# A change to a kernel

A Trainium2 kernel in raw Bass. Each change is traced through the code before it is run; then its result is given, and at the end why.

## The inputs

The reference program's inputs, by name, type and shape:

~~~text
x: float32 [3125, 256]
src: int32 [50000]
dst: int32 [50000]
edge_type_8: int32 [50000]
edge_weight: float32 [50000]
L0_gnn_weight: float32 [256, 256]
L0_gnn_bias: float32 [256]
L1_gnn_weight: float32 [8, 256, 256]
L1_gnn_bias: float32 [256]
~~~

## The kernel

This version passes the check below. Parts that the changes do not touch are left out, as marked.

~~~python
import concourse.bass as bass
from concourse import mybir
from contextlib import ExitStack
def gnn_kernel(nc, x, src, dst, etype, ew, w0, b0, w1, b1, out):
    f32, i32 = mybir.dt.float32, mybir.dt.int32
    bf16, f16, f32r = mybir.dt.bfloat16, mybir.dt.float16, mybir.dt.float32r
    ALU = mybir.AluOpType
    ACT = mybir.ActivationFunctionType
    AX = mybir.AxisListType
    ds = bass.ds
    P = 128
    N, D = x.shape
    E = src.shape[0]
    R = w1.shape[0]
    KC = D // P
    NB = -(-N // P)
    NFULL = N // P
    NREST = N - NFULL * P
    NP = NB * P
    EP = 125
    EC = E // EP
    T = -(-E // P) + NB
    U = 16
    AHEAD = 8
    TI = T // U
    CI = EC // U
    assert EP * EC == E and TI * U == T and CI * U == EC and CI == NB and TI == CI + 1
    TU = 5
    assert NB % TU == 0 and D == KC * P and P == 128
    SR = 8
    G = 4
    U0 = 2 * G
    STEPS0 = NB + 1
    EC0 = STEPS0 * U0
    SCAT0 = (EC - EC0) // U0
    EC1 = 19 * U
    HALF = NB // 2 + 1
    SCAT1 = (EC - EC1) // U0
    assert (SCAT0 + STEPS0) * U0 == EC and SCAT1 * U0 + EC1 == EC
    LAG = 4
    FR = 2
    SPLIT = EC1 // U + 1
    RF = 4
    NSF = (5, 2)
    EPS = 1e-5
    KEY_LOW = 16
    table0 = nc.dram_tensor("table0", [NP, D], f32, kind="Internal").ap()
    table1 = nc.dram_tensor("table1", [R * NP, D], f32, kind="Internal").ap()
    tables = (table0, table1)
    scattered = [nc.dram_tensor(f"scattered{i}", [P * T, 2 - i], f32, kind="Internal").ap() for i in range(2)]
    ctx = ExitStack()
    with ctx:
        def sb(name, shape, dt=f32):
            return ctx.enter_context(nc.sbuf_tensor(name, shape, dt))
        at = {}
        def sb_under(name, shape, dt=f32):
            at[name] = nc.sbuf_base
            return sb(name, shape, dt)
        def sb_over(under, name, shape, dt):
            return nc.alloc_sbuf_tensor_at(name, shape, dt, offset=at[under])
        def sem(name):
            return ctx.enter_context(nc.semaphore(name))
# ... lines 63 to 67 left out
        before = sb("before", [P, P])
# ... lines 69 to 81 left out
        rstd = sb("rstd", [P, NB])
        shift = sb("shift", [P, NB])
        bn6 = sb("bn6", [P, NB, 6])
        eps_t = sb("eps_t", [P, 1])
        h_ring = sb("h_ring", [P, TU, D])
        hT_ring = sb_under("hT_ring", [P, TU, KC, P])
        hT_hi = sb_over("hT_ring", "hT_hi", [P, TU, KC, P], f32r)
        edge_mem = sb_under("edge_mem", [P, KC * R * D])
        w1_hi = sb_over("edge_mem", "w1_hi", [P, KC, R, D], f32r)
        edge_mem = edge_mem[0:EP, 0:9 * EC].rearrange("p (a c) -> p a c", a=9)
        src_i, dst_i, type_i, tmp_i = (edge_mem[:, k, :].bitcast(i32) for k in range(4))
        ew_f, tmp_f, key_lo = (edge_mem[:, 4 + k, :] for k in range(3))
        pos_t = [edge_mem[:, 7 + k, :] for k in range(2)]
        ew16, ew16_0 = (sb(f"ew16_{i}", [EP, EC0], bf16) for i in range(2))
        ew_part = [sb(f"ew_part{i}", [EP, EC0]) for i in (1, 2)]
        row_f = sb("row_f", [EP, EC])
        bucket = sb("bucket", [EP, EC], f16)
        hi16 = [sb(f"hi16_{i}", [EP, EC], f16) for i in range(2)]
        lo16 = [sb(f"lo16_{i}", [EP, EC], f16) for i in range(2)]
        pos_p = [sb(f"pos_p{i}", [EP, EC], f16) for i in range(2)]
        mask_mem = sb_under("mask_mem", [P, NB * EC], bf16)
        mask = mask_mem[0:EP, :].rearrange("p (b c) -> p b c", b=NB)
        w1_sb = mask_mem[:, 0:2 * KC * R * D].bitcast(f32).rearrange("p (k r d) -> p k r d", k=KC, r=R)
        w1_lo = sb_over("mask_mem", "w1_lo", [P, KC, R, D], f32r)
        scan = sb("scan", [P, P * 80])
        scan3 = scan[0:EP, 0:NB * EC].rearrange("p (b c) -> p b c", b=NB)
        stage1 = scan[:, 0:TU * R * D].rearrange("p (u r d) -> p u r d", u=TU, r=R)
        row_tot = sb("row_tot", [EP, NB])
# ... lines 110 to 119 left out
        hT_lo = sb_over("oh_t", "hT_lo", [P, TU, KC, P], f32r)
        oh_p = sb("oh_p", [EP, FR, P, G], f16)
        idx = [sb(f"idx{i}", [P, T], i32) for i in range(2)]
        local = [sb(f"local{i}", [P, T]) for i in range(2)]
        ew_s = sb("ew_s", [P, T])
        idx_ring = sb("idx_ring", [P, U], i32)
        rows = sb("rows", [P, U, D])
        oh_f = [sb(f"oh_f{k}", [EP, FR, P, G], f16)[:, :, :, :] for k in range(2)] + [
            rows[0:EP, 2 * k:2 * k + 2, :].bitcast(bf16).rearrange("p (r u) d -> p r (u d)", r=FR)
            .rearrange("p r (m g) -> p r m g", g=G) for k in range(3)]
        back = rows[:, 8:12, :].rearrange("p u d -> p (u d)")[:, 0:2 * T].rearrange("p (t k) -> p t k", k=2)
        stage0 = rows[:, 12, :]
        back1 = rows[:, 0:2, :].rearrange("p u d -> p (u d)")[:, 0:T]
        pay1 = row_f[:, 0:EC - EC1]
        place1 = row_f[:, EC - EC1:2 * (EC - EC1)].bitcast(i32)
        key_hold = mask_mem[:, 2 * KC * R * D:2 * KC * R * D + 2 * T].bitcast(f32)
        spare = hT_ring[0:EP, 1:TU, :, :].rearrange("p u k m -> p (u k m)")
        pay = spare[:, 0:2 * (EC - EC0)].rearrange("p (c k) -> p c k", k=2)
        place = spare[:, 2 * (EC - EC0):3 * (EC - EC0)].bitcast(i32)
        pay_ring = sb("pay_ring", [EP, U0, 2])
        place_ring = sb("place_ring", [EP, U0], i32)
        oh_m = sb("oh_m", [P, U, P])
        free0 = oh_m[:, :, :].rearrange("p u m -> p (u m)")
        bank = [ctx.enter_context(nc.psum_tensor(f"bank{i}", [P, 512], f32)) for i in range(8)]
        TB = (0, 1, 6, 7)
        assert TU == len(TB) + 1
        def transposed(u):
            return bank[TB[u % len(TB)]][:, 0:D].rearrange("p (k n) -> p k n", k=KC)
        def table_bank(g):
            return bank[2 + g]
        bank_h0 = bank[5][:, 0:D].rearrange("p (k n) -> p k n", k=KC)
        RANK = bank[7]
        def message_bank(u):
            return bank[2 + u // 2 % 4][:, u % 2 * D:(u % 2 + 1) * D]
        RING = 8
# ... lines 155 to 163 left out
        s_dve = sem("s_dve")
# ... lines 165 to 171 left out
        s_rowtot = [sem(f"s_rowtot{i}") for i in range(2)]
        s_total = [sem(f"s_total{i}") for i in range(2)]
        s_colend = [sem(f"s_colend{i}") for i in range(2)]
        s_colcum = [sem(f"s_colcum{i}") for i in range(2)]
        s_ended = [sem(f"s_ended{i}") for i in range(2)]
        s_tilerow = [sem(f"s_tilerow{i}") for i in range(2)]
        s_ohp = sem("s_ohp")
        s_ewpart = sem("s_ewpart")
        s_sortready = sem("s_sortready")
        s_ewready = sem("s_ewready")
        s_sortfree = sem("s_sortfree")
        s_sorted = [sem(f"s_sorted{i}") for i in range(2)]
        s_decoded = [sem(f"s_decoded{i}") for i in range(2)]
        s_stats = [sem(f"s_stats{i}") for i in range(2)]
        s_std = [sem(f"s_std{i}") for i in range(2)]
        s_norm = [sem(f"s_norm{i}") for i in range(2)]
        s_h = [sem(f"s_h{i}") for i in range(2)]
        s_tp = [sem(f"s_tp{i}") for i in range(2)]
        s_hT = [sem(f"s_hT{i}") for i in range(2)]
        s_hlo = sem("s_hlo")
        s_whi = sem("s_whi")
        s_wlo = sem("s_wlo")
# ... lines 194 to 216 left out
        def _(sp):
            def edges(a):
                return a.rearrange("(p c) -> p c", p=EP)
# ... lines 220 to 236 left out
            with sp.Fori(0, NB) as b:
                sp.wait_ge(s_staged[0], b + 1)
                sp.dma_start(table0[ds(b * P, P), :], stage0).then_inc(s_stored0, 16)
            for u in range(U0):
                sp.wait_ge(s_scat[u], 16 * SCAT0)
            sp.dma_start(back, scattered[0].rearrange("(p t) k -> p t k", p=P)).then_inc(s_back[0], 16)
            sp.wait_ge(s_place, 1)
            for k in range(KC):
# ... lines 245 to 260 left out
        def _(pool):
# ... lines 262 to 270 left out
            def scatter_columns(layer, i, first):
# ... lines 272 to 274 left out
                for u in range(U0):
                    if u % G == 0:
# ... lines 277 to 280 left out
                        nc.gpsimd.tensor_copy(place_ring[:, u:u + G],
                                              places[:, ds(i * U0 + u, G)]).then_inc(s_payring, 1)
                        pool.wait_ge(s_payring, i * (U0 // G) + (u // G + 1 + layer * SCAT0 * (U0 // G)))
                        pool.nop(nofuse=True)
                    pool.indirect_dma_start(
                        out=scattered[layer][:, :],
                        out_offset=bass.IndirectOffsetOnAxis(ap=place_ring[:, u:u + 1], axis=0),
                        in_=pay_ring[:, u, 0:width], in_offset=None).then_inc(s_scat[u], 16)
            pool.wait_ge(s_zeroed, 32)
            pool.wait_ge(s_pay, 1)
# ... lines 291 to 293 left out
            for layer in range(2):
# ... lines 295 to 306 left out
                with pool.Fori(0, TI) as i:
                    for u in range(U):
                        if u % RF == 0:
                            pool.wait_ge(s_idx, i * (U // RF) + (u // RF + layer * (T // RF) + 1))
                            pool.nop(nofuse=True)
                        pool.indirect_dma_start(
# ... lines 313 to 316 left out
        def _(act):
            steps = [0]
            def step(ins):
                steps[0] += 1
                ins.then_inc(s_act, 1)
                act.wait_ge(s_act, steps[0])
            act.wait_ge(s_x, 32)
            act.wait_ge(s_const, 2)
            def mean(b):
                nc.scalar.activation(x1_sb[:, ds(b, 1), :], x_sb[:, ds(b, 1), :], ACT.Identity, scale=-1.0 / D,
                                     accum_out=st_mean[:, ds(b, 1)]).then_inc(s_stats[0], 1)
            def deviation(b):
                nc.scalar.activation(x1_sb[:, ds(b, 1), :], x_sb[:, ds(b, 1), :], ACT.Square,
                                     bias=st_mean[:, ds(b, 1)],
                                     accum_out=st_sq[:, ds(b, 1)]).then_inc(s_stats[0], 1)
            mean(0)
            with act.Fori(1, NB) as b:
                mean(b)
            act.wait_ge(s_stats[0], NB)
            deviation(0)
            with act.Fori(1, NB) as b:
                deviation(b)
            act.wait_ge(s_stats[0], 2 * NB)
            nc.scalar.activation(st_std[:, :], st_sq[:, :], ACT.Sqrt, bias=eps_t[:, 0:1],
                                 scale=1.0 / D).then_inc(s_std[0], 1)
            act.wait_ge(s_norm[0], 1)
            def ew_fields(i, u):
                act.wait_ge(s_ohp, i * (U0 // G) + (u // G + 1))
                for v in range(u, u + G):
                    for k in range(2):
                        last = nc.scalar.activation(oh_f[3 + k][:, u // G % FR, :, v % G],
                                                    oh_p[:, u // G % FR, :, v % G], ACT.Copy,
                                                    scale=ew_part[k][:, ds(i * U0 + v, 1)])
                    last.then_inc(s_ewready, 1)
            act.wait_ge(s_ewpart, 1)
            def table0_block(b, first):
                nc.scalar.activation(h_ring[:, 0, :], x_sb[:, ds(b, 1), :], ACT.Relu, bias=shift[:, ds(b, 1)],
                                     scale=rstd[:, ds(b, 1)]).then_inc(s_h[0], 1)
                ew_fields(b, 0)
                act.wait_ge(s_tp[0], b + 1)
                nc.scalar.activation(hT_ring[:, 0, :, :], bank_h0, ACT.Copy).then_inc(s_hT[0], 1)
                ew_fields(b, G)
                act.wait_ge(s_mm[0], b + 1)
                if not first:
                    act.wait_ge(s_stored0, b * 16)
                nc.scalar.activation(stage0, bank[6][:, 0:D], ACT.Copy).then_inc(s_staged[0], 1)
            table0_block(0, True)
            with act.Fori(1, NB) as b:
                table0_block(b, False)
            for u in range(0, U0, G):
                ew_fields(NB, u)
            def refill(layer, u, t):
                nc.scalar.activation(idx_ring[:, u:u + RF], idx[layer][:, ds(t, RF)], ACT.Copy).then_inc(s_idx, 1)
            def feed(layer, i, last):
                for u in range(U):
                    if layer == 0 and not (last and u + AHEAD >= U):
                        if u % AHEAD == 0:
                            act.wait_ge(s_ohm, i * (U // AHEAD) + (u // AHEAD + 2))
                        scaled((u + AHEAD) % U, i * U + (u + AHEAD))
                    if u % RF == RF - 1 and not last:
                        act.wait_ge(s_msg, i * U + (u + 1 + layer * T))
                        refill(layer, u + 1 - RF, i * U + (u + 1 - RF + U))
            def scaled(u, t):
                nc.scalar.activation(oh_m[:, u, :], oh_m[:, u, :], ACT.Copy,
                                     scale=ew_s[:, ds(t, 1)]).then_inc(s_ohw, 1)
            for layer in range(2):
                if layer == 1:
                    def norm_part(n, part):
                        act.wait_ge(s_stats[1], n)
                        nc.scalar.activation(st_std[:, part], st_sq[:, part], ACT.Sqrt, bias=eps_t[:, 0:1],
                                             scale=1.0 / D).then_inc(s_std[1], 1)
                        act.wait_ge(s_norm[1], n)
                    def hidden(u, b):
                        nc.scalar.activation(h_ring[:, u, :], x1_sb[:, ds(b, 1), :], ACT.Relu,
                                             bias=shift[:, ds(b, 1)], scale=rstd[:, ds(b, 1)]).then_inc(s_h[1], 1)
                    def high_part(i, u):
                        act.wait_ge(s_tp[1], i * TU + (u + 1))
                        nc.scalar.activation(hT_hi[:, u, :, :], transposed(u), ACT.Copy).then_inc(s_hT[1], 1)
                    norm_part(1, slice(0, TU))
                    for u in range(TU):
# ... lines 397 to 400 left out
                    for u in range(TU):
                        hidden(u, TU + u)
                    def hidden_group(i, last):
                        for u in range(TU):
                            act.wait_ge(s_mm[1], i * (TU * G1) + (u + 1 - TU) * G1)
                            high_part(i, u)
                            if not last:
                                hidden(u, i * TU + (u + TU))
                    with act.Fori(1, NB // TU - 1) as i:
                        hidden_group(i, False)
                    hidden_group(NB // TU - 1, True)
                act.wait_ge(s_decoded[layer], 1)
                if layer == 1:
                    act.wait_ge(s_msg, T)
                for u in range(0, U, RF):
                    refill(layer, u, u)
                if layer == 0:
                    act.wait_ge(s_ohm, 1)
                    for u in range(AHEAD):
                        scaled(u, u)
                    act.wait_ge(s_x1, NB)
                    nc.scalar.activation(agg1[:, :, :], bias1[:, :].rearrange("p (b d) -> p b d", b=1)
                                         .broadcast_to([P, NB, D]), ACT.Copy).then_inc(s_agginit, 1)
                if layer == 0:
                    with act.Fori(0, SPLIT) as i:
                        feed(0, i, False)
                    act.wait_ge(s_w, 16 * (1 + KC))
                    act.wait_ge(s_sorted[1], 1)
                    act.wait_ge(s_pay, 2)
                    for k in range(KC):
                        nc.scalar.activation(w1_hi[:, k, :, :], w1_sb[:, k, :, :], ACT.Copy).then_inc(s_whi, 1)
                with act.Fori(0 if layer else SPLIT, TI - 1) as i:
                    feed(layer, i, False)
                feed(layer, TI - 1, True)
        @block.vector
        def _(dve):
            steps = [0]
            def step(ins):
                steps[0] += 1
                ins.then_inc(s_dve, 1)
                dve.wait_ge(s_dve, steps[0])
            V = nc.vector
            dve.sem_inc(s_acc, 1)
            dve.wait_ge(s_const, 1)
            V.tensor_scalar(before[:, :], iota_p[:, :], part[:, 0:1], None, ALU.is_gt)
            V.tensor_scalar(upto[:, :], iota_p[0:NB, 0:NB], part[0:NB, 0:1], None, ALU.is_ge)
            step(V.tensor_scalar(ident[:, :], iota_p[:, :], part[:, 0:1], None, ALU.is_equal))
            V.sem_inc(s_ident, 1)
            def buckets(layer):
                node = dst_i if layer == 0 else src_i
                step(V.tensor_scalar(tmp_i[:, :], node[:, :], 7, None, ALU.logical_shift_right))
                step(V.tensor_copy(bucket[:, :], tmp_i[:, :]))
            def keys(layer):
                key_hi = pos_t[layer]
                node, other = (dst_i, src_i) if layer == 0 else (src_i, dst_i)
                step(V.tensor_scalar(tmp_i[:, :], node[:, :], P - 1, None, ALU.bitwise_and))
                step(V.tensor_copy(key_lo[:, :], tmp_i[:, :]))
                if layer == 0:
                    step(V.tensor_copy(row_f[:, :], other[:, :]))
                else:
                    step(V.tensor_copy(row_f[:, :], type_i[:, :]))
                    step(V.tensor_copy(tmp_f[:, :], other[:, :]))
                    step(V.scalar_tensor_tensor(row_f[:, :], row_f[:, :], float(NP), tmp_f[:, :],
                                                ALU.mult, ALU.add))
                step(V.tensor_copy(tmp_i[:, :], row_f[:, :]))
                step(V.tensor_scalar(tmp_i[:, :], tmp_i[:, :], 4, None, ALU.logical_shift_right))
                step(V.tensor_copy(key_hi[:, :], tmp_i[:, :]))
                step(V.scalar_tensor_tensor(tmp_f[:, :], key_hi[:, :], -float(KEY_LOW), row_f[:, :],
                                            ALU.mult, ALU.add))
                step(V.tensor_scalar(hi16[layer][:, :], key_hi[:, :], 1.0, None, ALU.add))
                step(V.scalar_tensor_tensor(lo16[layer][:, :], tmp_f[:, :], float(P), key_lo[:, :],
                                            ALU.mult, ALU.add))
            def masks(b):
                return V.tensor_scalar(mask[:, ds(b, 1), :], bucket[:, :], b_col(b), None, ALU.is_equal)
            def totals(layer):
                step(V.tensor_copy(row_tot[:, :], scan3[:, :, EC - 1]))
                V.sem_inc(s_rowtot[layer], 1)
                dve.wait_ge(s_total[layer], 1)
                step(V.tensor_scalar(tiles_f[:, :], RANK[:, 0:NB], float(P - 1), None, ALU.add))
                step(V.tensor_copy(tot_i[:, :], tiles_f[:, :]))
                step(V.tensor_scalar(tot_i[:, :], tot_i[:, :], 7, None, ALU.logical_shift_right))
                step(V.tensor_copy(tiles_f[:, :], tot_i[:, :]))
                step(V.tensor_tensor_scan(tile_end[:, :], tiles_f[:, :], tiles_f[:, :], 0.0,
                                          ALU.add, ALU.max))
                step(V.tensor_tensor(tile_end[:, :], tile_end[:, :], tiles_f[:, :], ALU.subtract))
                step(V.tensor_scalar(tile_end[:, :], tile_end[:, :], float(P), -1.0, ALU.mult, ALU.add))
                step(V.tensor_tensor(offs[0:EP, :], tile_end[0:EP, :], RANK[0:EP, 32:32 + NB], ALU.add))
                step(V.tensor_scalar(col_f[:, :], RANK[0:NB, 64:65], float(P - 1), None, ALU.add))
                step(V.tensor_copy(col_i[:, :], col_f[:, :]))
                step(V.tensor_scalar(col_i[:, :], col_i[:, :], 7, None, ALU.logical_shift_right))
                V.tensor_copy(col_f[:, :], col_i[:, :]).then_inc(s_colend[layer], 1)
                dve.wait_ge(s_colcum[layer], 1)
# ... lines 493 to 498 left out
            def place_block(b):
                return V.scalar_tensor_tensor(scan3[:, ds(b, 1), :], scan3[:, ds(b, 1), :], offs[0:EP, ds(b, 1)],
                                              mask[:, ds(b, 1), :], ALU.add, ALU.mult)
            def positions(layer):
                dve.wait_ge(s_possum[layer], 1)
                step(V.tensor_copy(tmp_i[:, :], RANK[0:EP, 0:EC]))
                step(V.tensor_scalar(tmp_i[:, :], tmp_i[:, :], 7, None, ALU.logical_shift_right))
                step(V.tensor_copy(pos_t[layer][:, :], tmp_i[:, :]))
                step(V.scalar_tensor_tensor(pos_p[layer][:, :], pos_t[layer][:, :], -float(P), RANK[0:EP, 0:EC],
                                            ALU.mult, ALU.add))
            b_tab = iota_p
            def b_col(b):
                return b_tab[0:EP, ds(b, 1)]
            def scan_block(b):
                m = mask[:, ds(b, 1), :].rearrange("p a c -> p (a c)")
                s = scan3[:, ds(b, 1), :].rearrange("p a c -> p (a c)")
                return V.tensor_tensor_scan(s, m, m, 0.0, ALU.add, ALU.max)
            def sort_fields(layer, i, u):
                c = i * (U if layer else U0) + u
                r = u // G % FR
                dve.wait_ge(s_sortfree, c + (SR - G + layer * EC0))
                own = [EP, P, G]
                def cols(a):
                    return a[:, ds(c, G)].rearrange("p (m g) -> p m g", m=1).broadcast_to(own)
                V.tensor_tensor(oh_p[:, r, :, :], iota_g16[0:EP, :, :], cols(pos_p[layer]),
                                ALU.is_equal).then_inc(s_ohp, 1)
                dve.wait_ge(s_ohp, i * ((U if layer else U0) // G) + (u // G + 1 + layer * (EC0 // G)))
                for k, f in enumerate([hi16[layer], lo16[layer]] + ([ew16_0] if layer == 0 else [])):
                    V.tensor_tensor(oh_f[k][:, r, :, :], oh_p[:, r, :, :], cols(f), ALU.mult)
            def sort_tile(layer, c, u):
                V.tensor_scalar(oh_t[:, u % SR, :], iota_t16[0:EP, :], pos_t[layer][:, ds(c, 1)], None,
                                ALU.is_equal).then_inc(s_sortready, 1)
            def hold_keys(layer):
                dve.wait_ge(s_sorted[layer], 1)
                part_hi = free0[:, 3 * T:4 * T] if layer == 0 else scan[:, 0:T]
                key = free0[:, 2 * T:3 * T] if layer == 0 else key_hold
                step(V.tensor_copy(part_hi, bank[0][:, 0:T]))
                step(V.scalar_tensor_tensor(key, part_hi, float(KEY_LOW * P), bank[1][:, 0:T],
                                            ALU.mult, ALU.add))
            def decode(layer):
                if layer == 0:
                    hold_keys(0)
                dec_i, dec_j = (free0[:, k * T:(k + 1) * T].bitcast(i32) for k in (0, 1))
                dec_f, dec_g = (free0[:, k * T:(k + 1) * T] for k in (2, 3))
                dve.wait_ge(s_back[layer], 16)
                if layer == 0:
                    step(V.tensor_tensor(dec_f, dec_f, back[:, :, 0], ALU.add))
                else:
                    step(V.tensor_tensor(dec_f, key_hold, back1, ALU.add))
                step(V.tensor_copy(dec_i, dec_f))
                step(V.tensor_scalar(dec_j, dec_i, 7, None, ALU.logical_shift_right))
                step(V.tensor_copy(dec_g, dec_j))
                step(V.tensor_scalar(idx[layer][:, :], dec_g, -float(KEY_LOW), 0.0, ALU.add, ALU.max))
                step(V.tensor_scalar(dec_j, dec_i, P - 1, None, ALU.bitwise_and))
                step(V.tensor_copy(local[layer][:, :], dec_j))
                step(V.tensor_scalar(dec_g, dec_f, 0.0, -2.0 * P, ALU.is_equal, ALU.mult))
                step(V.tensor_tensor(local[layer][:, :], local[layer][:, :], dec_g, ALU.add))
                if layer == 0:
                    step(V.tensor_copy(dec_g, bank[2][:, 0:T]))
                    step(V.tensor_tensor(dec_g, dec_g, bank[3][:, 0:T], ALU.add))
                    step(V.tensor_tensor(dec_g, dec_g, bank[4][:, 0:T], ALU.add))
                    step(V.tensor_tensor(ew_s[:, :], dec_g, back[:, :, 1], ALU.add))
                V.sem_inc(s_decoded[layer], 1)
            def one_hots(layer, t, u):
                own = [P, AHEAD, P]
                V.tensor_tensor(oh_m[:, u:u + AHEAD, :],
                                iota_p[:, :].rearrange("p (a m) -> p a m", a=1).broadcast_to(own),
                                local[layer][:, ds(t, AHEAD)].rearrange("p (a m) -> p a m", m=1).broadcast_to(own),
                                ALU.is_equal).then_inc(s_ohm, 1)
            dve.wait_ge(s_dst, 16)
            buckets(0)
            with dve.Fori(0, NB // TU) as i:
                for u in range(TU):
                    masks(i * TU + u).then_inc(s_mask, 1)
# ... lines 573 to 576 left out
            totals(0)
            with dve.Fori(0, NB // TU) as i:
                for u in range(TU):
                    place_block(i * TU + u).then_inc(s_placed, 1)
            dve.wait_ge(s_edges, 48)
            keys(0)
            step(V.tensor_copy(ew16_0[:, :], ew_f[:, 0:EC0]))
            step(V.tensor_tensor(tmp_f[:, 0:EC0], ew_f[:, 0:EC0], ew16_0[:, :], ALU.subtract))
            step(V.tensor_copy(ew16[:, :], tmp_f[:, 0:EC0]))
            V.tensor_copy(ew_part[0][:, :], ew16[:, :])
            V.tensor_tensor(ew_part[1][:, :], tmp_f[:, 0:EC0], ew16[:, :], ALU.subtract).then_inc(s_ewpart, 1)
            own = slice(EC0, EC)
            step(V.scalar_tensor_tensor(pay[:, :, 0], hi16[0][:, own], float(KEY_LOW * P), lo16[0][:, own],
                                        ALU.mult, ALU.add))
            step(V.tensor_copy(pay[:, :, 1], ew_f[:, own]))
            positions(0)
            step(V.scalar_tensor_tensor(place, pos_p[0][:, own], float(T), pos_t[0][:, own], ALU.mult, ALU.add))
            V.sem_inc(s_pay, 1)
            def sort_group(i):
                for u in range(U0):
                    if u % G == 0:
                        sort_fields(0, i, u)
                    sort_tile(0, i * U0 + u, u)
            def rank_block(b):
                masks(b).then_inc(s_mask, 1)
                dve.wait_ge(s_mask, b + (NB + 1))
                scan_block(b).then_inc(s_scan, 1)
            def init_block(b):
                V.tensor_tensor(x1_sb[:, ds(b, 1), :], x_sb[:, ds(b, 1), :],
                                bias0[:, :].rearrange("p (b d) -> p b d", b=1), ALU.add).then_inc(s_x1, 1)
            dve.wait_ge(s_std[0], 1)
            step(V.reciprocal(rstd[:, :], st_std[:, :]))
# ... lines 609 to 615 left out
            init_block(0)
            with dve.Fori(1, HALF) as i:
                sort_group(i)
                rank_block(i * 2 - 1)
# ... lines 620 to 622 left out
            totals(1)
            with dve.Fori(HALF, NB) as i:
                sort_group(i)
                for k in range(2):
                    place_block(i * 2 + (k - 2 * HALF)).then_inc(s_placed, 1)
                init_block(i)
            place_block(NB - 1).then_inc(s_placed, 1)
            sort_group(NB)
            decode(0)
            one_hots(0, 0, 0)
            positions(1)
            V.sem_inc(s_place, 1)
            own1 = slice(EC1, EC)
            step(V.scalar_tensor_tensor(pay1, hi16[1][:, own1], float(KEY_LOW * P), lo16[1][:, own1],
                                        ALU.mult, ALU.add))
            step(V.scalar_tensor_tensor(place1, pos_p[1][:, own1], float(T), pos_t[1][:, own1],
                                        ALU.mult, ALU.add))
            V.sem_inc(s_pay, 1)
            dve.wait_ge(s_x1, NB)
            def offsets(layer, t):
                _, offs = nc.values_load_multi_w_load_instructions(
                    tile_off[layer][0:1, ds(t, LAG)], engines=[mybir.EngineType.DVE], min_val=0,
                    max_val=(NB - 1) * D, skip_runtime_bounds_check_because="totals() clamps them")
                return offs
            def accumulate(layer, off, u, n):
                acc = (x1_sb if layer == 0 else agg1)[:, :, :].rearrange("p b d -> p (b d)")
                dve.wait_ge(s_acc, n + 1)
                V.tensor_tensor(acc[:, ds(off, D)], acc[:, ds(off, D)], message_bank(u), ALU.add).then_inc(s_acc, 1)
            def message_group(layer, i, first, last, sort):
                for u in range(U):
                    if u % LAG == 0 and (u >= LAG or not first):
                        offs = offsets(layer, i * U + (u - LAG))
                    if sort and u % G == 0:
                        sort_fields(1, i, u)
                    if u % 2 == 0 and (u >= LAG or not first):
# ... lines 658 to 683 left out
            def stats(b):
                V.bn_stats(bn6[:, b, :], x1_sb[:, b, :]).then_inc(s_agg[0], 1)
            def mean_and_var(part):
                dve.wait_ge(s_agg[0], part.stop)
                V.tensor_tensor(st_mean[:, part], bn6[:, part, 1], bn6[:, part, 4], ALU.add)
                V.tensor_tensor(st_sq[:, part], bn6[:, part, 2], bn6[:, part, 5], ALU.add)
                step(V.tensor_tensor(st_sum[:, part], bn6[:, part, 1], bn6[:, part, 4], ALU.subtract))
                step(V.tensor_tensor(st_sum[:, part], st_sum[:, part], st_sum[:, part], ALU.mult))
                V.scalar_tensor_tensor(st_sq[:, part], st_sum[:, part], D / 4.0, st_sq[:, part],
                                       ALU.mult, ALU.add).then_inc(s_stats[1], 1)
            def scale_and_shift(n, part):
                dve.wait_ge(s_std[1], n)
                step(V.reciprocal(rstd[:, part], st_std[:, part]))
                V.scalar_tensor_tensor(shift[:, part], st_mean[:, part], -0.5, rstd[:, part],
                                       ALU.mult, ALU.mult).then_inc(s_norm[1], 1)
            def low_part(i, u):
                dve.wait_ge(s_hT[1], i * TU + (u + 1))
                V.tensor_tensor(hT_lo[:, u, :, :], transposed(u), hT_hi[:, u, :, :].bitcast(f32),
                                ALU.subtract).then_inc(s_hlo, 1)
# ... lines 703 to 716 left out
            scale_and_shift(2, others)
            def stage_group(i, first, last=False):
                for u in range(TU):
                    if not first:
                        dve.wait_ge(s_stored1[u], i * 16)
                    for g in range(G1):
                        dve.wait_ge(s_mm[1], i * (TU * G1) + (u * G1 + g + 1))
                        V.tensor_copy(stage1[:, u, 2 * g:2 * g + 2, :].rearrange("p r d -> p (r d)"),
                                      table_bank(g)[:, :]).then_inc(s_bankfree[1], 1)
                    if not last:
                        low_part(i + 1, u)
# ... lines 728 to 739 left out
            for g in range(NB // TU):
                own = slice(g * TU, (g + 1) * TU)
                V.scalar_tensor_tensor(x1_sb[:, own, :], agg1[:, own, :], 0.0, x1_sb[:, own, :],
                                       ALU.max, ALU.add).then_inc(s_final, 1)
        @block.tensor
        def _(pe):
            TE = nc.tensor
# ... lines 747 to 760 left out
            def sum_places(layer):
                own = (slice(0, EP), slice(0, EC))
                pe.wait_ge(s_placed, layer * NB + 1)
                TE.matmul(RANK[own], zeros16[0:EP, 0:EP], zeros16[own], start=True, stop=False)
                with pe.Fori(0, NB // TU) as i:
                    for u in range(TU):
                        b = i * TU + u
                        pe.wait_ge(s_placed, b + (layer * NB + 1))
                        TE.matmul(RANK[own], ident[0:EP, 0:EP], scan3[:, ds(b, 1), :], start=False, stop=False)
                TE.matmul(RANK[own], zeros16[0:EP, 0:EP], zeros16[own],
                          start=False, stop=True).then_inc(s_possum[layer], 1)
            def transposes(i, u, first):
                pe.wait_ge(s_h[1], i * TU + (u + 1))
                if u == TU - 1 or not first:
                    pe.wait_ge(s_hlo, i * TU + (1 if u == TU - 1 else 0 if u == 0 else u + 1 - TU))
                for k in range(KC):
                    last = TE.transpose(transposed(u)[:, k, :], h_ring[:, u, k * P:(k + 1) * P], ident[:, :])
                last.then_inc(s_tp[1], 1)
            def table_rows(i, u, first):
                pe.wait_ge(s_hlo, i * TU + (u + 1))
                for g in range(G1):
                    if not (first and u == 0):
                        pe.wait_ge(s_bankfree[1], i * (TU * G1) + (u * G1 + g + 1 - G1))
                    for k in range(KC):
                        for j, (h, w) in enumerate(((hT_hi, w1_hi), (hT_hi, w1_lo), (hT_lo, w1_hi))):
                            last = TE.matmul(table_bank(g)[:, :], h[:, u, k, :],
                                             w[:, k, 2 * g:2 * g + 2, :].rearrange("p r d -> p (r d)"),
                                             start=(k + j == 0), stop=(k == KC - 1 and j == 2))
                    last.then_inc(s_mm[1], 1)
            def table():
                pe.wait_ge(s_wlo, KC)
                for u in range(TU):
                    transposes(0, u, True)
                for u in range(TU):
                    table_rows(0, u, True)
                    transposes(1, u, False)
                with pe.Fori(1, NB // TU - 1) as i:
                    for u in range(TU):
                        table_rows(i, u, False)
                        transposes(i + 1, u, False)
                for u in range(TU):
                    table_rows(NB // TU - 1, u, False)
            def sort_edges(layer, kind):
                for k in range(NSF[layer]):
                    last = TE.matmul(bank[k][:, 0:T], zeros16[0:EP, 0:P], zeros16[0:EP, :],
                                     start=(kind == "open"), stop=(kind == "close"))
                if kind == "close":
                    last.then_inc(s_sorted[layer], 1)
            def sort_tile(layer, u, n1):
                if layer == 0:
                    pe.wait_ge(s_ewready, n1)
                pe.wait_ge(s_sortready, n1)
                for k in range(NSF[layer]):
                    last = TE.matmul(bank[k][:, 0:T], oh_f[k][:, u // G % FR, :, u % G], oh_t[:, u % SR, :],
                                     start=False, stop=False)
                last.then_inc(s_sortfree, 1)
            def message(layer, i, u, first):
                n1 = i * U + (u + 1 + layer * T)
                if layer == 0:
                    pe.wait_ge(s_ohw, n1)
                else:
                    pe.wait_ge(s_ohm, i * (U // AHEAD) + (u // AHEAD + 1 + T // AHEAD))
                pe.wait_ge(s_gather[u], i * 16 + 16 * (1 + layer * TI))
                if u % 2 == 0 and not (first and u < RING and layer == 0):
                    pe.wait_ge(s_acc, i * U + (u + 3 - RING + layer * T))
                TE.matmul(message_bank(u), oh_m[:, u, :], rows[:, u, :],
                          start=True, stop=True).then_inc(s_msg, 1)
            rank_products(0)
            pe.wait_ge(s_zero, 1)
            sum_places(0)
            pe.wait_ge(s_w, 16)
            sort_edges(0, "open")
            def sort_group(i, block=True):
                for u in range(U0):
                    sort_tile(0, u, i * U0 + (u + 1))
                    if block and u == 1:
                        pe.wait_ge(s_h[0], i + 1)
                        for k in range(KC):
                            last = TE.transpose(bank_h0[:, k, :], h_ring[:, 0, k * P:(k + 1) * P],
                                                ident[:, :])
                        last.then_inc(s_tp[0], 1)
                    if block and u == 4:
                        pe.wait_ge(s_hT[0], i + 1)
                        for k in range(KC):
                            last = TE.matmul(bank[6][:, 0:D], hT_ring[:, 0, k, :], w0_sb[:, k, :],
                                             start=(k == 0), stop=(k == KC - 1))
                        last.then_inc(s_mm[0], 1)
            with pe.Fori(0, HALF) as i:
                sort_group(i)
# ... lines 850 to 854 left out
            sum_places(1)
            pe.wait_ge(s_decoded[0], 1)
            sort_edges(1, "open")
            def group(layer, i, first, sort):
                for u in range(U):
                    message(layer, i, u, first)
                    if sort:
                        sort_tile(1, u, i * U + (EC0 + u + 1))
# ... lines 863 to 872 left out
_INS = ['x', 'src', 'dst', 'edge_type_8', 'edge_weight', 'L0_gnn_weight', 'L0_gnn_bias', 'L1_gnn_weight', 'L1_gnn_bias']
_OUTS = [((3125, 256), 'float32')]
def kernel(**inputs):
# ... lines 876 to 881 left out
    for name in _INS:
        a = _np.ascontiguousarray(inputs[name])
        arrays[f"in_{name}_dram"] = a
        args.append(nc.dram_tensor(f"in_{name}_dram", a.shape, _mybir.dt.from_np(a.dtype), kind="ExternalInput").ap())
    for i, (shape, dtype) in enumerate(_OUTS):
        dt = _mybir.dt.from_np(_np.dtype(dtype))
        args.append(nc.dram_tensor(f"out_{i}_dram", shape, dt, kind="ExternalOutput").ap())
# ... lines 889 to 892 left out
~~~

## The check

Each version is built for the chip and then run in the instruction-level simulator with its race detector on. The run must end, and the outputs must be finite and agree with the reference within bounds. A version can fail by a data race, a semaphore race, a deadlock, NaN or inf, wrong values, a read of memory that it has not written, or a refusal by the build. The simulator fills memory that was never written with NaN and refuses most reads of bytes that still belong to an earlier tile. The race detector takes semaphore waits and drains, with what follows from them, as order. Queue order serves between TensorE's matmuls and transposes, except in the row-tile case below; on another engine it does not order a compute instruction's write after an earlier compute instruction's read, whatever the distance. It also counts as data races, when nothing orders them, two engines on one PSUM bank and 32-partition quadrant, reads included; two matmuls from different row tiles of one tiling mode into one bank and quadrant; and two Pool instructions in which different Q7 cores both read or both write the same 16 partitions, the cores being counted from each operand's start partition. A wait on an engine's compute instruction covers its earlier compute instructions. Most reads of SBUF or PSUM bytes last written under another tensor's name are refused, padding included.

## Change 1, to the kernel above

~~~diff
--- before.py
+++ after.py
@@ -39,7 +39,6 @@
     assert (SCAT0 + STEPS0) * U0 == EC and SCAT1 * U0 + EC1 == EC
     LAG = 4
     FR = 2
-    SPLIT = EC1 // U + 1
     RF = 4
     NSF = (5, 2)
     EPS = 1e-5
@@ -88,7 +87,7 @@
         hT_hi = sb_over("hT_ring", "hT_hi", [P, TU, KC, P], f32r)
         edge_mem = sb_under("edge_mem", [P, KC * R * D])
         w1_hi = sb_over("edge_mem", "w1_hi", [P, KC, R, D], f32r)
-        edge_mem = edge_mem[0:EP, 0:9 * EC].rearrange("p (a c) -> p a c", a=9)
+        edge_mem = edge_mem[0:EP, 0:10 * EC].rearrange("p (a c) -> p a c", a=10)
         src_i, dst_i, type_i, tmp_i = (edge_mem[:, k, :].bitcast(i32) for k in range(4))
         ew_f, tmp_f, key_lo = (edge_mem[:, 4 + k, :] for k in range(3))
         pos_t = [edge_mem[:, 7 + k, :] for k in range(2)]
@@ -96,7 +95,7 @@
         ew_part = [sb(f"ew_part{i}", [EP, EC0]) for i in (1, 2)]
         row_f = sb("row_f", [EP, EC])
         bucket = sb("bucket", [EP, EC], f16)
-        hi16 = [sb(f"hi16_{i}", [EP, EC], f16) for i in range(2)]
+        hi = [sb("hi16", [EP, EC], f16), edge_mem[:, 9, :]]
         lo16 = [sb(f"lo16_{i}", [EP, EC], f16) for i in range(2)]
         pos_p = [sb(f"pos_p{i}", [EP, EC], f16) for i in range(2)]
         mask_mem = sb_under("mask_mem", [P, NB * EC], bf16)
@@ -178,9 +177,10 @@
         s_ohp = sem("s_ohp")
         s_ewpart = sem("s_ewpart")
         s_sortready = sem("s_sortready")
-        s_ewready = sem("s_ewready")
+        s_fieldready = sem("s_fieldready")
         s_sortfree = sem("s_sortfree")
         s_sorted = [sem(f"s_sorted{i}") for i in range(2)]
+        s_index = [sem(f"s_index{i}") for i in range(2)]
         s_decoded = [sem(f"s_decoded{i}") for i in range(2)]
         s_stats = [sem(f"s_stats{i}") for i in range(2)]
         s_std = [sem(f"s_std{i}") for i in range(2)]
@@ -347,7 +347,7 @@
                         last = nc.scalar.activation(oh_f[3 + k][:, u // G % FR, :, v % G],
                                                     oh_p[:, u // G % FR, :, v % G], ACT.Copy,
                                                     scale=ew_part[k][:, ds(i * U0 + v, 1)])
-                    last.then_inc(s_ewready, 1)
+                    last.then_inc(s_fieldready, 1)
             act.wait_ge(s_ewpart, 1)
             def table0_block(b, first):
                 nc.scalar.activation(h_ring[:, 0, :], x_sb[:, ds(b, 1), :], ACT.Relu, bias=shift[:, ds(b, 1)],
@@ -367,8 +367,15 @@
                 ew_fields(NB, u)
             def refill(layer, u, t):
                 nc.scalar.activation(idx_ring[:, u:u + RF], idx[layer][:, ds(t, RF)], ACT.Copy).then_inc(s_idx, 1)
-            def feed(layer, i, last):
+            def hi_fields(i, u):
+                act.wait_ge(s_ohp, i * (U // G) + (u // G + 1 + EC0 // G))
+                for v in range(u, u + G):
+                    nc.scalar.activation(oh_f[0][:, u // G % FR, :, v % G], oh_p[:, u // G % FR, :, v % G],
+                                         ACT.Copy, scale=hi[1][:, ds(i * U + v, 1)]).then_inc(s_fieldready, 1)
+            def feed(layer, i, last, sort=False):
                 for u in range(U):
+                    if sort and u % G == 0:
+                        hi_fields(i, u)
                     if layer == 0 and not (last and u + AHEAD >= U):
                         if u % AHEAD == 0:
                             act.wait_ge(s_ohm, i * (U // AHEAD) + (u // AHEAD + 2))
@@ -409,12 +416,13 @@
                     with act.Fori(1, NB // TU - 1) as i:
                         hidden_group(i, False)
                     hidden_group(NB // TU - 1, True)
-                act.wait_ge(s_decoded[layer], 1)
+                act.wait_ge(s_index[layer], 1)
                 if layer == 1:
                     act.wait_ge(s_msg, T)
                 for u in range(0, U, RF):
                     refill(layer, u, u)
                 if layer == 0:
+                    act.wait_ge(s_decoded[0], 1)
                     act.wait_ge(s_ohm, 1)
                     for u in range(AHEAD):
                         scaled(u, u)
@@ -422,14 +430,15 @@
                     nc.scalar.activation(agg1[:, :, :], bias1[:, :].rearrange("p (b d) -> p b d", b=1)
                                          .broadcast_to([P, NB, D]), ACT.Copy).then_inc(s_agginit, 1)
                 if layer == 0:
-                    with act.Fori(0, SPLIT) as i:
-                        feed(0, i, False)
+                    with act.Fori(0, EC1 // U) as i:
+                        feed(0, i, False, True)
+                    feed(0, EC1 // U, False)
                     act.wait_ge(s_w, 16 * (1 + KC))
                     act.wait_ge(s_sorted[1], 1)
                     act.wait_ge(s_pay, 2)
                     for k in range(KC):
                         nc.scalar.activation(w1_hi[:, k, :, :], w1_sb[:, k, :, :], ACT.Copy).then_inc(s_whi, 1)
-                with act.Fori(0 if layer else SPLIT, TI - 1) as i:
+                with act.Fori(0 if layer else EC1 // U + 1, TI - 1) as i:
                     feed(layer, i, False)
                 feed(layer, TI - 1, True)
         @block.vector
@@ -467,7 +476,7 @@
                 step(V.tensor_copy(key_hi[:, :], tmp_i[:, :]))
                 step(V.scalar_tensor_tensor(tmp_f[:, :], key_hi[:, :], -float(KEY_LOW), row_f[:, :],
                                             ALU.mult, ALU.add))
-                step(V.tensor_scalar(hi16[layer][:, :], key_hi[:, :], 1.0, None, ALU.add))
+                step(V.tensor_scalar(hi[layer][:, :], key_hi[:, :], 1.0, None, ALU.add))
                 step(V.scalar_tensor_tensor(lo16[layer][:, :], tmp_f[:, :], float(P), key_lo[:, :],
                                             ALU.mult, ALU.add))
             def masks(b):
@@ -523,7 +532,7 @@
                 V.tensor_tensor(oh_p[:, r, :, :], iota_g16[0:EP, :, :], cols(pos_p[layer]),
                                 ALU.is_equal).then_inc(s_ohp, 1)
                 dve.wait_ge(s_ohp, i * ((U if layer else U0) // G) + (u // G + 1 + layer * (EC0 // G)))
-                for k, f in enumerate([hi16[layer], lo16[layer]] + ([ew16_0] if layer == 0 else [])):
+                for k, f in ((0, hi[0]), (1, lo16[0]), (2, ew16_0)) if layer == 0 else ((1, lo16[1]),):
                     V.tensor_tensor(oh_f[k][:, r, :, :], oh_p[:, r, :, :], cols(f), ALU.mult)
             def sort_tile(layer, c, u):
                 V.tensor_scalar(oh_t[:, u % SR, :], iota_t16[0:EP, :], pos_t[layer][:, ds(c, 1)], None,
@@ -548,7 +557,8 @@
                 step(V.tensor_copy(dec_i, dec_f))
                 step(V.tensor_scalar(dec_j, dec_i, 7, None, ALU.logical_shift_right))
                 step(V.tensor_copy(dec_g, dec_j))
-                step(V.tensor_scalar(idx[layer][:, :], dec_g, -float(KEY_LOW), 0.0, ALU.add, ALU.max))
+                V.tensor_scalar(idx[layer][:, :], dec_g, -float(KEY_LOW), 0.0, ALU.add,
+                                ALU.max).then_inc(s_index[layer], 1)
                 step(V.tensor_scalar(dec_j, dec_i, P - 1, None, ALU.bitwise_and))
                 step(V.tensor_copy(local[layer][:, :], dec_j))
                 step(V.tensor_scalar(dec_g, dec_f, 0.0, -2.0 * P, ALU.is_equal, ALU.mult))
@@ -586,7 +596,7 @@
             V.tensor_copy(ew_part[0][:, :], ew16[:, :])
             V.tensor_tensor(ew_part[1][:, :], tmp_f[:, 0:EC0], ew16[:, :], ALU.subtract).then_inc(s_ewpart, 1)
             own = slice(EC0, EC)
-            step(V.scalar_tensor_tensor(pay[:, :, 0], hi16[0][:, own], float(KEY_LOW * P), lo16[0][:, own],
+            step(V.scalar_tensor_tensor(pay[:, :, 0], hi[0][:, own], float(KEY_LOW * P), lo16[0][:, own],
                                         ALU.mult, ALU.add))
             step(V.tensor_copy(pay[:, :, 1], ew_f[:, own]))
             positions(0)
@@ -633,7 +643,7 @@
             positions(1)
             V.sem_inc(s_place, 1)
             own1 = slice(EC1, EC)
-            step(V.scalar_tensor_tensor(pay1, hi16[1][:, own1], float(KEY_LOW * P), lo16[1][:, own1],
+            step(V.scalar_tensor_tensor(pay1, hi[1][:, own1], float(KEY_LOW * P), lo16[1][:, own1],
                                         ALU.mult, ALU.add))
             step(V.scalar_tensor_tensor(place1, pos_p[1][:, own1], float(T), pos_t[1][:, own1],
                                         ALU.mult, ALU.add))
@@ -807,8 +817,7 @@
                 if kind == "close":
                     last.then_inc(s_sorted[layer], 1)
             def sort_tile(layer, u, n1):
-                if layer == 0:
-                    pe.wait_ge(s_ewready, n1)
+                pe.wait_ge(s_fieldready, n1)
                 pe.wait_ge(s_sortready, n1)
                 for k in range(NSF[layer]):
                     last = TE.matmul(bank[k][:, 0:T], oh_f[k][:, u // G % FR, :, u % G], oh_t[:, u % SR, :],
~~~

### Trace

1. The hunks in order.
- `SPLIT` goes; its value was `EC1 // U + 1`.
- `edge_mem` is viewed as 10 rows instead of 9.
- `hi16[1]`, an f16 tensor, becomes `hi[1] = edge_mem[:, 9, :]`, f32.
- `s_ewready` becomes `s_fieldready`; `s_index[0..1]` are new.
- `ew_fields` increments `s_fieldready`.
- `hi_fields` is new on ACT: reads `oh_p` and `hi[1]`, writes `oh_f[0]`. `feed` gains `sort`.
- The first `refill`s wait on `s_index[layer]`; `s_decoded[0]` is waited for only before `scaled`.
- The layer 0 loop becomes 19 trips with `sort`, then trip 19, then the rest.
- `keys`, `pay` and `pay1` use `hi`.
- Of the `oh_f` buffers, DVE `sort_fields(1, ...)` writes only `oh_f[1]`.
- `decode` writes `idx` with `.then_inc(s_index[layer], 1)` in place of `step`.
- PE `sort_tile` waits for `s_fieldready` in both layers.

2. Constants. N=3125 and D=256 give NB=25 and KC=2. `CI == NB` gives EC=400 and E=50000; T=391+25=416, TI=26. U0=8, STEPS0=26, EC0=208, SCAT0=24, EC1=304, SCAT1=12, old SPLIT=20. The ACT trips are 0..18, 19, 20..24 and 25, which is what 0..19, 20..24 and 25 were.

3. Does row 9 fit, and who else owns it? `edge_mem` has KC·R·D = 512·R floats. The old view needed 3600, so R is at least 8 and there are at least 4096 floats; 4000 fit. Row 9 is floats 3600..3999, used by no other view. Only `w1_hi` lies over it. `keys(1)` writes `hi[1]` under the name `edge_mem` before any use. SBUF use falls by one f16 `[EP, 400]` tensor.

4. Can `w1_hi` be written while `hi[1]` is still read? ACT waits for `s_sorted[1]` and `s_pay` at 2. `V.sem_inc(s_pay, 1)` follows the stepped `pay1`. The closing matmul follows 304 sort tiles, each behind `pe.wait_ge(s_fieldready, n1)`, so ACT's own reads have completed. Closed by those two waits.

5. Counts of `s_fieldready`. Layer 0 adds 8 per step over 26 steps, 208 in all. Layer 1 adds one per `v`, 16 per trip over 19 trips. PE asks for `i * U + (EC0 + u + 1)`: 209 at the first tile, 353 at i=9, u=0, and 512 at i=18, u=15. The sum 208+304 is 512. Only ACT increments it, in order.

6. Counts of `s_ohp`. Layer 0 leaves 208/4=52. `hi_fields` asks for 53 at i=0, u=0; 89 at i=9, u=0; and 52+72+4=128 at i=18, u=12. DVE makes 52+76=128. The counts agree.

7. Can ACT overwrite an `oh_f[0]` slot that PE still reads? DVE first waits on `s_sortfree` for `c + (SR - G + EC0)`. The initial value of that semaphore is in a left-out part; the formula makes sense with a start of SR=8, so that tiles through c-5 are done. These are the last users of the same half of the ring. DVE then writes `oh_p` and increments `s_ohp`, for which ACT waits. The chain PE, DVE, ACT orders the overwrite, including the DVE writes left from layer 0. ACT's reads of `oh_p` finish before PE may pass `s_fieldready`, so the next `oh_p` write is ordered too.

8. Legality and values of `hi_fields`. An ACTIVATE takes a per-partition `[P, 1]` scale, as the Trainium skill states on the ScalarE page. The scale is f32, all operands start at partition 0, and the output has the form `ew_fields` uses. `key_hi` + 1 is near 8·3200/16+1=1601 for R=8, exact in f16. The mixed f32 and f16 inputs of `pay1` stay numerically the same.

9. Can the new ACT work close a wait cycle? `hi_fields(i, 4)` follows `act.wait_ge(s_ohm, 2i+2)` at u=0. PE needs it for sort tile 4, hence for message 5. If DVE issues that `one_hots` before it needs message 5, nothing closes. At u=8 the new call precedes the `s_ohm` wait, so sort tiles 8..11 are fed. The `one_hots` calls inside `message_group` are left out, so their place is not shown; no deadlock follows from the printed lines.

10. `s_index` and the hazards inside `decode`. The `idx` write reads `dec_g` without its own step. The next op writes `dec_j`, and its step waits on a later DVE instruction, covering the `idx` write before `dec_g` is rewritten. ACT reads `idx` behind `s_index`. DVE is safe against itself here.

11. What did the old wait on `s_decoded` also protect? In layer 0 `decode` continues after `idx` with `dec_j`, `local`, `dec_g`, the three bank sums, and last `V.tensor_tensor(ew_s[:, :], dec_g, back[:, :, 1], ALU.add)`. `back` is `rows[:, 8:12, :]` flattened, `[:, 0:2 * T]`: 832 of 1024 floats, so slots 8, 9, 10 and the first 64 floats of slot 11. That read comes about eight stepped DVE instructions after `s_index[0]` is raised.

12. Who writes those bytes next? After `s_index[0]` reaches 1, ACT runs `for u in range(0, U, RF): refill(layer, u, u)` at once, raising `s_idx` to 4. Pool in trip 0 waits at u=8 for `s_idx` at 0+(2+0+1)=3, then issues the indirect DMA for tile 8. PE's `rows[:, u, :]` and `s_gather[u]` show its destination is the row slot of that u. This is a write to `rows[:, 8, :]`, over `back` for t 0..127.

13. Does anything order that DMA after the `ew_s` read? Its chain is `idx` write, `s_index[0]`, `refill`, `s_idx`, Pool. The chain ends at a DVE instruction earlier than the read. ACT's new `act.wait_ge(s_decoded[0], 1)` stands after all four refills, and the second round of refills comes too late to matter. PE's wait on `s_decoded[0]` does not hold Pool. Pool's lines before its loop are partly left out; the printed loop waits only on `s_idx`. Before the change `s_decoded[0]` supplied the order through ACT; on the printed lines nothing does now.

14. The other aliases of `rows`. `oh_f[2..4]` in slots 0..5 are finished, since `hold_keys(0)` waits for `s_sorted[0]` before `idx`. `back[:, :, 0]` is read in a stepped op before `idx`. In layer 1 `back1` is likewise read before `idx`, so `s_index[1]` covers it. Only `back[:, :, 1]` is exposed.

15. Weighing. The sort split, its counts and the overlay close. The moved `refill` lets the layer 0 gathers into slots 8..11 start while DVE has yet to read the scattered edge weights there. That is an unordered write against a read on any schedule, whether or not the bytes change in time. A possible cycle in step 9 rests on unseen lines and ranks below. The forecast is a data race on `rows` between Pool's gather and the `ew_s` addition; only an unseen Pool wait could avert it.

Verdict before the run: it fails with a data race (chance of passing: 14 in 100).

### Result

The version failed with a data race.

~~~text
RaceCondition: Single-core race (core 0)
READ(rows) without proper synchronization with prior op WRITE(rows) that updates s_gather8 to 16, but this READ only waited on s_gather8 >= 0. The prior op is SDMA packets on SWDGE queue 0 (qPoolDynamic) engines 0,1,2,3,4,5,6,7,8,9,10,11,12,13,14,15 (#200 on engine 0).
Prior Instruction I-346 :  PL DMACopy out=[dt.float32@rows_set+2048:[[4096, 128], [1, 256]]] in=[dt.float32@table0_set:[[256, 3200], [1, 256]], dt.int32@idx_ring_set+8:[[16, 128], [1, 1]], R[Pool_last_index_344]] queue=qPoolDynamic mode=Copy oob_is_err=True cce_op=AluOpType.bypass single_packet=False ant_dge_precooked=False  update:S[s_gather8]+=16
Current Instruction I-2197 : DVE TensorTensor wait:S[s_dve]>=78 out=[dt.float32@ew_s_set:[[416, 128], [1, 416]]] in=[dt.float32@oh_m_set+1248:[[2048, 128], [1, 416]], dt.float32@rows_set+2049:[[4096, 128], [2, 416]]] op=AluOpType.add  update:S[s_dve]++1
~~~

## Trying a fix

Steps 11 to 13 found it: I-346 is Pool's gather into `rows` slot 8 (offset 2048), signalled on `s_gather8`; I-2197 is the `ew_s` addition reading `back[:, :, 1]` from offset 2049. ACT must wait for `s_decoded[0]` before the refills for slots 8 onward; slots 0..7 stay early.

~~~diff
--- before.py
+++ after.py
@@ -421,7 +421,8 @@
                     act.wait_ge(s_msg, T)
                 for u in range(0, U, RF):
+                    if layer == 0 and u == 2 * RF:
+                        act.wait_ge(s_decoded[0], 1)
                     refill(layer, u, u)
                 if layer == 0:
-                    act.wait_ge(s_decoded[0], 1)
                     act.wait_ge(s_ohm, 1)
                     for u in range(AHEAD):
~~~

Pool issues gather 8 only at `s_idx` 3. That third refill now follows `s_decoded[0]`, which DVE raises after the stepped `ew_s` addition, so slots 8..11 are ordered. Slots 0..7 hold no part of `back`. No count or space changes, and `decode(0)` needs nothing from the delayed refills. The remaining risk is a fault behind the first one, chiefly a cycle between `hi_fields` and the unprinted `one_hots` calls of step 9; it looks unlikely. Chance of passing: 83 in 100.

The patched version passed the check.

The run confirms the cause: with `s_decoded[0]` ahead of the refill at u=8 the race is gone and no further fault showed, though the patched version was not run on a chip. The patch cures the fault. It gives up the early refills for tiles 8 to 15; slots 12..15 hold no part of `back`. Forming `ew_s` before the `idx` write would also order the read, but would raise `s_index[0]` later.

## Why change 1 failed

The deciding rule, that engines are ordered only through semaphores, is on the Trainium skill's architecture page, which calls unsynchronised access a real hazard. A wait on one DVE instruction says nothing of a later DVE read. Before the change ACT waited for the end of `decode` ahead of every refill, and so kept Pool from these slots. On a chip the gather could replace edge weights before they are read (not run).

The trace in hindsight. The forecast of the trace was right, and steps 11 to 13, which decided it, hold. Step 13 allowed for an unseen Pool wait; the message shows none that orders this pair.

Step 9's possible wait cycle rested on the left-out lines of `message_group`, and step 7's start value of `s_sortfree` on left-out lines. The patched version keeps `hi_fields` and ends with right values, so neither fails in the simulator; the printed lines still do not show why. Step 14 passes over `stage0`, which is slot 12 of `rows` and is read by SP's stores; the passing run shows no race there, but the printed lines do not show what orders the last store before gather 12.

To carry over. When a wait is moved to an earlier milestone of another engine's sequence, list that sequence's later reads and writes and check them through every alias: the reads against what the released work writes, the writes against what it reads or writes.
